# A change to a kernel

A Trainium2 kernel in raw Bass. Each change is traced through the code before it is run; then its result is given, and at the end why.

## The inputs

From the reference program:

~~~python
kernel_name = 'mk_conv_preact_d1_conv_nchw64_bc1bca'
_drawn_inputs = setup_inputs
def setup_inputs(seed: int = 0):
    np.random.seed(seed)
    _w = jnp.asarray
    def _rec_inputs():
        import jax
        import jax.numpy as jnp
        _gk = jax.random.key(seed)
        x = -7.109e-05 + 0.9999 * jax.random.normal(jax.random.fold_in(_gk, 1), (16, 64, 256, 256), jnp.float32)
        return x
    x = _rec_inputs()
    def _L0_conv_setup():
        import jax, jax.numpy as jnp
        import numpy as np
        EPS = 1e-08
        QMAX = 127.0
        def _act_quant(x):
            xc = jnp.clip(x, -8.0, 8.0)
            s = jnp.maximum(jnp.max(jnp.abs(jax.lax.stop_gradient(xc))), EPS) / QMAX
            x_int = jnp.clip(jnp.round(xc / s), -QMAX, QMAX)
            return xc + jax.lax.stop_gradient(x_int * s - xc)
        def _weight_quant(w):
            s = jnp.maximum(jnp.mean(jnp.abs(w), axis=(1, 2, 3), keepdims=True), EPS)
            w_q = jnp.clip(jnp.round(w / s), -1.0, 1.0)
            return w + jax.lax.stop_gradient(w_q * s - w)
        key = jax.random.key(seed)
        k1, k2 = jax.random.split(key)
        x = jax.random.normal(k1, (16, 64, 256, 256), dtype=jnp.float32)
        w = jax.random.normal(k2, (64, 64, 1, 1), dtype=jnp.float32) * np.sqrt(2.0 / 64.0)
        return {'x': x, 'weight': w}
    _L0_conv_all = _L0_conv_setup()
    _L0_conv_in = {k: v for k, v in _L0_conv_all.items() if k in ('weight', )}
    del _L0_conv_all
    return {
        "x": x,
        "L0_conv_weight": _L0_conv_in["weight"],
    }
def setup_inputs(seed=0):
    import zlib
    import numpy as np
    out = dict(_drawn_inputs(seed))
    spreads = {}
    factors = {}
    for name, (base, spread) in spreads.items():
        noise = np.random.default_rng([zlib.crc32(name.encode()), seed]).standard_normal(out[name].shape)
        drawn = base * np.exp(spread * noise) if base else spread * noise
        out[name] = jnp.asarray(drawn.astype(out[name].dtype))
    for name, factor in factors.items():
        out[name] = (out[name] * factor).astype(out[name].dtype)
    return out
~~~

## The kernel

This version passes the check below. Lines that stand in the diff are not repeated here, as marked.

~~~python
from contextlib import ExitStack
import concourse.bass as bass
from concourse import mybir
ALU = mybir.AluOpType
ACT = mybir.ActivationFunctionType
AX_X = mybir.AxisListType.X
F32 = mybir.dt.float32
BF16 = mybir.dt.bfloat16
I16 = mybir.dt.int16
P = 128
COLS = 4096
HALF = COLS // 2
KEPT = 5
RING1 = 7
RING2 = 8
SLOTS = RING1 + KEPT
TURN = 2 * RING1
PRE = 8
BANK = 512
GROUPS_NORM = 32
GN_EPS = 1e-5
QUANT_EPS = 1e-8
QMAX = 127.0
CLIP = 8.0
PIECES = 3
FOLD = PIECES * BANK
PLAIN = COLS - 2 * FOLD
def preact_quant_conv_kernel(nc: bass.Bass, x: bass.AP, weight: bass.AP, out: bass.AP):
    B, C, H, W = x.shape
    PIX = H * W
    CO = weight.shape[0]
    assert CO == C and 2 * C == P
    group_size = C // GROUPS_NORM * PIX
    TILES = B
    TC = C * PIX // (P * COLS)
    CHUNKS = TILES * TC
    N1 = CHUNKS - TC
    REST = TC - KEPT
    USES = REST + N1
# ... lines 40 to 45 stand in the diff
    BLOCK2 = BLOCK1 // TC
    OWN = P // TC
    assert GC == 4 and BLOCK1 == 32 and BLOCK2 == 4 and OWN == GC * BLOCK2
    assert PRE + TURNS * TURN == N1 and TURNS * KEPT_PART == KEPT * COLS and KEPT_PART % BANK == 0
    assert TC < EARLY <= 2 * TC and TC == RING2 and REST <= RING1
    flat = x.rearrange("b c h w -> (b c h w)")
    x_chunks = flat.rearrange("(k p f) -> k p f", p=P, f=COLS)
    x_rows = flat.rearrange("(t p c f) -> t c p f", p=P, c=TC, f=COLS)
    out_rows = out.rearrange("b c h w -> (b c h w)").rearrange("(t p c f) -> t c p f", p=P, c=TC, f=COLS)
    w_rows = weight.rearrange("o i a b -> o (i a b)")
    with ExitStack() as ctx:
        def sb(name, shape, dt=F32):
            return ctx.enter_context(nc.sbuf_tensor(name, shape, dt))
        def sem(name):
            return ctx.enter_context(nc.semaphore(name))
        ring = sb("ring", [P, SLOTS, COLS])
        halves = ring[:, :, :].rearrange("p s (h f) -> p (s h) f", h=2)
        kept_parts = ring[:, RING1:SLOTS, :].rearrange("p s f -> p (s f)").rearrange("p (t e) -> p t e", e=KEPT_PART)
        levels = sb("levels", [P, 2, HALF], I16)
        ints = levels[:, :, :].bitcast(BF16)
        shared = levels[:, :, :].rearrange("p h f -> p (h f)").bitcast(F32)
        folded = [shared[:, n * BANK:(n + 1) * BANK] for n in range(PIECES)]
        first_sums = sb("first_sums", [P, TC])
# ... lines 69 to 80 stand in the diff
        out_scale = sb("out_scale", [P, 1])
        w_small = sb("w_small", [P, 4])
        w_lhsT = sb("w_lhsT", [P, P], BF16)
        ident = sb("ident", [P, P])
# ... lines 85 to 91 stand in the diff
            taken[0] += cols
            assert taken[0] <= HALF
            return shared[:, taken[0] - cols:taken[0]]
        w_dup = small(C)
        w_below = small(C)
        w_half = small(C // 2).bitcast(BF16)
        w_tern = small(P // 2).bitcast(BF16)
        ident_bf = small(P // 2).bitcast(BF16)
        in_block1 = small(P // BLOCK1)
# ... lines 101 to 110 stand in the diff
        first_mean_ps = banks[:, 2, 0:1]
        w_ps = banks[:, 3, 0:P]
        pair_junk = product[:, 1, :]
# ... lines 114 to 121 stand in the diff
        masks_ready = sem("masks_ready")
        ident_ready = sem("ident_ready")
        matrices_ready = sem("matrices_ready")
        w_tern_ready = sem("w_tern_ready")
        w_transposed = sem("w_transposed")
        w_lhsT_ready = sem("w_lhsT_ready")
        kept_loaded = [sem(f"kept_loaded{c}") for c in range(KEPT)]
        first_summed = sem("first_summed")
        first_mean_made = sem("first_mean_made")
        first_mean_kept = sem("first_mean_kept")
        kept_squared = sem("kept_squared")
        first_merged = sem("first_merged")
        grouped = [sem(f"grouped{s}") for s in range(RING1)]
        x_folded = sem("x_folded")
        piece_summed = sem("piece_summed")
        part_made = sem("part_made")
        mean_kept = sem("mean_kept")
# ... lines 139 to 153 stand in the diff
        scaled = sem("scaled")
        clip_done = sem("clip_done")
        multiplied = sem("multiplied")
        combined = sem("combined")
        kept_stored = [sem(f"kept_stored{c}") for c in range(KEPT)]
        stored = [sem(f"stored{s}") for s in range(SLOTS)]
        def slot1(i):
            return (i + SHIFT) % RING1
        def loads1(i, t):
            first = [k for k in range(RING1) if slot1(k) == slot1(i)][0]
            return t * (16 * TURN // RING1) + 16 * ((i - first) // RING1 + 1)
        def slot2(t, c):
            if isinstance(t, int) and t * TC + c < EARLY:
# ... lines 167 to 172 stand in the diff
            return t + ((c - EARLY) // RING2 + 2)
        block = ctx.enter_context(nc.Block())
        @block.sync
        def _(sp):
            for c in range(KEPT):
                sp.dma_start(ring[:, RING1 + c, :], x_rows[0, c]).then_inc(kept_loaded[c], 16)
            for i in range(REST):
                sp.dma_start(ring[:, slot1(i), :], x_rows[0, KEPT + i]).then_inc(grouped[slot1(i)], 16)
            def load1(g, t):
                i = REST + g
                if i >= RING1:
                    sp.wait_ge(maxed, t * TURN + (i - RING1 + 1))
                sp.dma_start(ring[:, slot1(i), :], x_chunks[t * TURN + (TC + g)]).then_inc(grouped[slot1(i)], 16)
            for g in range(PRE):
                load1(g, 0)
            with sp.Fori(0, TURNS) as t:
                for g in range(PRE, PRE + TURN):
                    load1(g, t)
            def load2(t, c):
                s = slot2(t, c)
                m = t * TC + c
# ... lines 194 to 200 stand in the diff
            for c in range(KEPT, TC):
                load2(0, c)
            for c in range(TC):
                load2(1, c)
            with sp.Fori(2, TILES) as t:
# ... lines 206 to 212 stand in the diff
        @block.gpsimd
        def _(pool):
            pool.memset(own_chunk[:, :], 1.0).then_inc(filled, 1)
            pool.memset(in_block1, 1.0).then_inc(filled, 1)
            pool.memset(in_block2, 1.0).then_inc(filled, 1)
# ... lines 218 to 224 stand in the diff
            tables = [(own_chunk[:, :], OWN), (in_block1, BLOCK1), (in_block2, BLOCK2)]
            for table, width in tables:
                pool.affine_select(out=table, in_=table, compare_op=ALU.is_ge, fill=0.0, base=0,
                                   pattern=[[-width, P // width]], channel_multiplier=1).then_inc(masked, 1)
            pool.wait_ge(masked, 3)
            for table, width in tables:
                pool.affine_select(out=table, in_=table, compare_op=ALU.is_ge, fill=0.0, base=width - 1,
                                   pattern=[[width, P // width]], channel_multiplier=-1).then_inc(masks_ready, 1)
            def fold(g, t):
                i = REST + g
                chunk = ring[:, slot1(i), :]
                pool.wait_ge(grouped[slot1(i)], loads1(i, t))
                for n in range(PIECES):
                    if isinstance(t, int) and t == 0 and g == 0:
                        pool.wait_ge(first_summed, 1)
                    elif n + 1 < PIECES:
                        pool.wait_ge(piece_summed, t * (TURN * (PIECES - 1)) + ((g - 1) * (PIECES - 1) + n + 1))
                    else:
                        pool.wait_ge(part_made, t * TURN + g)
                    a = PLAIN + n * BANK
                    pool.tensor_tensor(folded[n], chunk[:, a:a + BANK], chunk[:, a + FOLD:a + FOLD + BANK],
                                       ALU.add).then_inc(x_folded, 1)
            for g in range(PRE):
                fold(g, 0)
            with pool.Fori(0, TURNS) as t:
                for g in range(PRE, PRE + TURN):
                    fold(g, t)
        @block.scalar
        def _(act):
            for h in range(2):
                act.dma_start(w_dup[h:P:2, :], w_rows).then_inc(w_loaded, 16)
            def close(g, t):
# ... lines 257 to 327 stand in the diff
            store(TILES - 1, TC - 1)
        @block.vector
        def _(dve):
            steps = [0]
            def then(instruction):
# ... lines 333 to 339 stand in the diff
                                    .broadcast_to([P, TC, GC, BLOCK2]),
                                    1.0, None, ALU.mult).then_inc(matrices_ready, 1)
            then(nc.vector.tensor_reduce(parity, ident[:, :].rearrange("p (i h) -> p h i", h=2), AX_X, ALU.add))
            dve.wait_ge(masks_ready, 3)
            for m, table, width in ((neg_mean1, in_block1, BLOCK1), (neg_mean2, in_block2, BLOCK2)):
                nc.vector.tensor_scalar(m[:, :].rearrange("p (q e) -> p q e", e=width),
                                        table.rearrange("p (q e) -> p q e", e=1).broadcast_to([P, P // width, width]),
                                        -1.0 / group_size, None, ALU.mult).then_inc(matrices_ready, 1)
            dve.wait_ge(w_loaded, 32)
            then(nc.vector.tensor_reduce(w_small[:, 0:1], w_dup, AX_X, ALU.add, apply_absolute_value=True))
            then(nc.vector.tensor_scalar(w_small[:, 1:2], w_small[:, 0:1], 1.0 / C, QUANT_EPS, ALU.mult, ALU.max))
            then(nc.vector.tensor_scalar(w_small[:, 2:3], w_small[:, 1:2], 0.5, None, ALU.mult))
            then(nc.vector.tensor_scalar(w_small[:, 3:4], w_small[:, 1:2], -0.5, None, ALU.mult))
            then(nc.vector.tensor_scalar(w_below, w_dup, w_small[:, 3:4], None, ALU.is_lt))
            then(nc.vector.scalar_tensor_tensor(w_half, w_dup, w_small[:, 2:3], w_below, ALU.is_gt, ALU.subtract))
            nc.vector.tensor_tensor(w_tern.rearrange("p (i h) -> p i h", h=2),
                                    w_half.rearrange("p (i h) -> p i h", h=1).broadcast_to([P, C, 2]),
                                    parity.rearrange("p (i h) -> p i h", i=1).broadcast_to([P, C, 2]),
                                    ALU.mult).then_inc(w_tern_ready, 1)
            dve.wait_ge(w_transposed, 1)
            nc.vector.tensor_copy(w_lhsT[:, :], w_ps).then_inc(w_lhsT_ready, 1)
            for c in range(TC):
                if c < KEPT:
                    s = RING1 + c
                    dve.wait_ge(kept_loaded[c], 16)
                else:
                    s = slot1(c - KEPT)
                    dve.wait_ge(grouped[s], loads1(c - KEPT, 0))
                then(nc.vector.scalar_tensor_tensor(pair_junk, halves[:, 2 * s, :], 0.0, halves[:, 2 * s + 1, :],
# ... lines 369 to 469 stand in the diff
                i = REST + g
                if not (isinstance(t, int) and t == 0 and g < 2):
                    pe.wait_ge(mean_kept, t * TURN + (g - 1))
                pe.wait_ge(grouped[slot1(i)], loads1(i, t))
                for n in range(PLAIN // BANK):
                    pe.matmul(parts_ps[g % 2], neg_mean1[:, :], ring[:, slot1(i), n * BANK:(n + 1) * BANK],
                              start=(n == 0), stop=False)
                for n in range(PIECES):
                    pe.wait_ge(x_folded, t * (TURN * PIECES) + (g * PIECES + n + 1))
                    pe.matmul(parts_ps[g % 2], neg_mean1[:, :], folded[n], start=False,
                              stop=(n + 1 == PIECES)).then_inc(piece_summed if n + 1 < PIECES else part_made, 1)
            pe.wait_ge(first_summed, 1)
# ... lines 482 to 514 stand in the diff
_OUTS = [((16, 64, 256, 256), 'float32')]
def kernel(**inputs):
    import numpy as _np
    import concourse.bacc as _bacc
    from concourse import mybir as _mybir
    from concourse.bass_utils import run_bass_kernel_spmd as _run
    nc = _bacc.Bacc("TRN2", target_bir_lowering=False, num_devices=1)
    arrays, args = {}, []
    for name in _INS:
        a = _np.ascontiguousarray(inputs[name])
        arrays[f"in_{name}_dram"] = a
        args.append(nc.dram_tensor(f"in_{name}_dram", a.shape, _mybir.dt.from_np(a.dtype), kind="ExternalInput").ap())
    for i, (shape, dtype) in enumerate(_OUTS):
        dt = _mybir.dt.from_np(_np.dtype(dtype))
        args.append(nc.dram_tensor(f"out_{i}_dram", shape, dt, kind="ExternalOutput").ap())
    preact_quant_conv_kernel(nc, *args)
    r = _run(nc, [arrays], core_ids=[0])
    return r.results[0]["out_0_dram"]
~~~

## The check

Each version is built for the chip and then run in the instruction-level simulator with its race detector on. The run must end, and the outputs must be finite and agree with the reference within bounds. A version can fail by a data race, a semaphore race, a deadlock, NaN or inf, wrong values, a read of memory that it has not written, or a refusal by the build. The simulator fills memory that was never written with NaN and refuses most reads of bytes that still belong to an earlier tile. The race detector takes semaphore waits and drains, with what follows from them, as order. Queue order serves between TensorE's matmuls and transposes, except in the row-tile case below; on another engine it does not order a compute instruction's write after an earlier compute instruction's read, whatever the distance. It also counts as data races, when nothing orders them, two engines on one PSUM bank and 32-partition quadrant, reads included; two matmuls from different row tiles of one tiling mode into one bank and quadrant; and two Pool instructions in which different Q7 cores both read or both write the same 16 partitions, the cores being counted from each operand's start partition. A wait on an engine's compute instruction covers its earlier compute instructions. Most reads of SBUF or PSUM bytes last written under another tensor's name are refused, padding included.

## Change 1, to the kernel above

~~~diff
--- before.py
+++ after.py
@@ -40,6 +40,9 @@
     TURNS = (N1 - PRE) // TURN
     SHIFT = (-(USES - RING1)) % RING1
     KEPT_PART = KEPT * COLS // TURNS
+    SOON = N1 + 1 - TURN
+    EXTRA = 2
+    HALVED = 2
     EARLY = min(SLOTS + KEPT, 2 * TC - 1)
     GC = P // (group_size // COLS)
     BLOCK1 = P // GC
@@ -69,12 +72,16 @@
         first_sum = sb("first_sum", [P, 1])
         first_sq_sums = sb("first_sq_sums", [P, REST + TURNS])
         first_sq_maxs = sb("first_sq_maxs", [P, REST + TURNS])
+        tail_sum = sb("tail_sum", [P, 1])
+        tail_max = sb("tail_max", [P, 1])
+        eps = sb("eps", [P, 1])
         group_stats = sb("group_stats", [P, 2, N1 + 1])
         square_sums = sb("square_sums", [P, N1 + 1])
         square_maxs = sb("square_maxs", [P, N1 + 1])
         largest = sb("largest", [P, 1])
-        peak = sb("peak", [1, 2])
+        largest_so_far = sb("largest_so_far", [P, 2])
         amax = sb("amax", [P, 8])
+        by_row = sb("by_row", [P, 2, TILES - 1, TC])
         row_stats = sb("row_stats", [P, 2, TILES])
         act_affine = sb("act_affine", [P, 2, TILES])
         tile_affine = sb("tile_affine", [P, 2, 2, 1])
@@ -85,7 +92,6 @@
         neg_mean1 = sb("neg_mean1", [P, P])
         neg_mean2 = sb("neg_mean2", [P, P])
         pick = sb("pick", [P, P])
-        ones_row = sb("ones_row", [1, P])
         own_chunk = sb("own_chunk", [P, TC])
         taken = [0]
         def small(cols):
@@ -101,10 +107,10 @@
         in_block2 = small(P // BLOCK2)
         heads1 = small(P // BLOCK1)
         parity = small(2)
+        taken[0] = FOLD
         var_eps = small(N1 + 1)
         std = small(N1 + 1)
         work = small(2 * (N1 + 1)).rearrange("p (s n) -> p s n", s=2)
-        by_row = small(2 * N1).rearrange("p (s t k) -> p s t k", s=2, k=TC)
         product = ctx.enter_context(nc.psum_tensor("product", [P, 2, HALF], F32))
         banks = product[:, :, :].rearrange("p h (b n) -> p (h b) n", n=BANK)
         parts_ps = [banks[:, b, :] for b in range(2)]
@@ -114,8 +120,7 @@
         kept_squares = product[:, :, :].rearrange("p h f -> p (h f)")[:, 2 * HALF - KEPT_PART:2 * HALF]
         var_ps = banks[:, 2, 0:N1 + 1]
         picked_ps = banks[:, 3, 0:2 * (N1 + 1)]
-        row_ps = banks[0:1, 0, 0:P]
-        peak_ps = banks[:, 1, 0:1]
+        row_ps = banks[:, 0, 0:P]
         w_loaded = sem("w_loaded")
         filled = sem("filled")
         masked = sem("masked")
@@ -139,15 +144,15 @@
         squared = sem("squared")
         maxed = sem("maxed")
         var_made = sem("var_made")
-        var_kept = sem("var_kept")
         std_guess = sem("std_guess")
         rows_maxed = sem("rows_maxed")
         row_turned = sem("row_turned")
         picked = sem("picked")
         peak_kept = sem("peak_kept")
-        peak_spread = sem("peak_spread")
         amax_guess = sem("amax_guess")
+        stats_ready = sem("stats_ready")
         quant_ready = sem("quant_ready")
+        affine_ready = sem("affine_ready")
         vec_step = sem("vec_step")
         loaded = [sem(f"loaded{s}") for s in range(SLOTS)]
         tile_affine_set = sem("tile_affine_set")
@@ -167,6 +172,8 @@
                 m = t * TC + c
                 return RING1 + m if m < KEPT else m - KEPT
             return (c - EARLY + 2 * TC) % RING2
+        def at_quarter(q):
+            return slice(q % 2 * (HALF // 2), (q % 2 + 1) * (HALF // 2))
         def uses2(t, c):
             if isinstance(t, int) and t * TC + c < EARLY:
                 return 1
@@ -194,7 +201,7 @@
                 if isinstance(t, int) and m < SLOTS:
                     sp.wait_ge(maxed, USES - SLOTS + m + 1)
                 elif isinstance(t, int) and m < EARLY:
-                    sp.wait_ge(kept_stored[m - SLOTS], 16)
+                    sp.wait_ge(kept_stored[m - SLOTS], 32 if m - SLOTS < HALVED else 16)
                 else:
                     sp.wait_ge(stored[s], 16 * (uses2(t, c) - 1))
                 sp.dma_start(ring[:, s, :], x_rows[t, c]).then_inc(loaded[s], 16)
@@ -206,7 +213,7 @@
                 for c in range(TC):
                     load2(t, c)
             for c in range(KEPT):
-                sp.wait_ge(kept_stored[c], 16)
+                sp.wait_ge(kept_stored[c], 32 if c < HALVED else 16)
             for s in range(RING1 + EARLY - SLOTS):
                 last = max(m for m in range(KEPT, CHUNKS) if slot2(m // TC, m % TC) == s)
                 sp.wait_ge(stored[s], 16 * uses2(last // TC, last % TC))
@@ -218,7 +225,8 @@
             pool.memset(heads1, 0.0).then_inc(filled, 1)
             pool.memset(ident[:, :], 0.0).then_inc(filled, 1)
             pool.memset(ident_bf, 0.0).then_inc(filled, 1)
-            pool.wait_ge(filled, 6)
+            pool.memset(eps[:, :], GN_EPS).then_inc(filled, 1)
+            pool.wait_ge(filled, 7)
             for m, width, n in ((ident[:, :], 1, P), (ident_bf, 1, P), (heads1, BLOCK1, P // BLOCK1)):
                 pool.affine_select(out=m, in_=m, compare_op=ALU.not_equal, fill=1.0, base=0,
                                    pattern=[[-width, n]], channel_multiplier=1).then_inc(ident_ready, 1)
@@ -257,71 +265,110 @@
                 k = t * TURN + g
                 act.wait_ge(part_made, k + 1)
                 nc.scalar.activation(parts_ps[g % 2], parts_ps[g % 2], ACT.Copy,
-                                     accum_out=group_stats[:, 0, bass.ds(k, 1)]).then_inc(mean_kept, 1)
+                                     accum_out=group_stats[:, 0, bass.ds(k + 1, 1)]).then_inc(mean_kept, 1)
             def squares(g, t):
                 k = t * TURN + g
                 chunk = ring[:, slot1(REST + g), :]
                 act.wait_ge(mean_kept, k + 1)
-                nc.scalar.activation(chunk, chunk, ACT.Square, bias=group_stats[:, 0, bass.ds(k, 1)],
-                                     accum_out=square_sums[:, bass.ds(k, 1)]).then_inc(squared, 1)
+                nc.scalar.activation(chunk, chunk, ACT.Square, bias=group_stats[:, 0, bass.ds(k + 1, 1)],
+                                     accum_out=square_sums[:, bass.ds(k + 1, 1)]).then_inc(squared, 1)
+            def squares_of_last():
+                act.wait_ge(mean_kept, N1)
+                for h, total in ((0, square_sums[:, N1:N1 + 1]), (1, tail_sum[:, :])):
+                    part = halves[:, 2 * slot1(USES - 1) + h, :]
+                    nc.scalar.activation(part, part, ACT.Square, bias=group_stats[:, 0, N1:N1 + 1],
+                                         accum_out=total).then_inc(squared, 1)
             def squares_of_rest(i):
                 chunk = ring[:, slot1(i), :]
                 act.wait_ge(first_mean_kept, 1)
-                nc.scalar.activation(chunk, chunk, ACT.Square, bias=group_stats[:, 0, N1:N1 + 1],
+                nc.scalar.activation(chunk, chunk, ACT.Square, bias=group_stats[:, 0, 0:1],
                                      accum_out=first_sq_sums[:, i:i + 1]).then_inc(squared, 1)
-            def squares_of_kept(t):
-                nc.scalar.activation(kept_squares, kept_parts[:, bass.ds(t, 1), :], ACT.Square,
-                                     bias=group_stats[:, 0, N1:N1 + 1],
-                                     accum_out=first_sq_sums[:, bass.ds(t + REST, 1)]).then_inc(kept_squared, 1)
-            def turn(t, last=False):
-                for g in range(PRE, PRE + TURN):
-                    if not (last and g + 1 == PRE + TURN):
-                        close(g + 1, t)
-                    squares(g, t)
-                    if g == PRE + 1:
-                        squares_of_kept(t)
+            def squares_of_kept(j):
+                nc.scalar.activation(kept_squares, kept_parts[:, bass.ds(j, 1), :], ACT.Square,
+                                     bias=group_stats[:, 0, 0:1],
+                                     accum_out=first_sq_sums[:, bass.ds(j + REST, 1)]).then_inc(kept_squared, 1)
+            def roots(n, first, cols):
+                act.wait_ge(var_made, n)
+                nc.scalar.activation(std[:, first:first + cols], var_ps[:, first:first + cols], ACT.Sqrt,
+                                     scale=-1.0, bias=eps[:, :]).then_inc(std_guess, 1)
+            act.wait_ge(filled, 7)
+            nc.scalar.activation(amax[:, 7:8], eps[:, :], ACT.Sqrt)
             for i in range(REST):
                 squares_of_rest(i)
             close(0, 0)
             for g in range(PRE):
                 close(g + 1, 0)
                 squares(g, 0)
+                if g == 1:
+                    squares_of_kept(0)
             with act.Fori(0, TURNS - 1) as t:
-                turn(t)
-            turn(TURNS - 1, last=True)
-            act.wait_ge(var_kept, 1)
-            nc.scalar.activation(std, var_eps, ACT.Sqrt).then_inc(std_guess, 1)
-            act.wait_ge(peak_spread, 1)
-            nc.scalar.activation(amax[:, 0:1], peak_ps, ACT.Sqrt).then_inc(amax_guess, 1)
+                for g in range(PRE, PRE + TURN):
+                    close(g + 1, t)
+                    squares(g, t)
+                    if g == PRE + 1:
+                        squares_of_kept(t + 1)
+            for g in range(PRE, PRE + TURN - 2):
+                close(g + 1, TURNS - 1)
+                squares(g, TURNS - 1)
+                if g == PRE + 4:
+                    roots(1, 0, SOON)
+            squares(PRE + TURN - 2, TURNS - 1)
+            close(PRE + TURN - 1, TURNS - 1)
+            squares_of_last()
+            roots(2, SOON, TURN)
+            act.wait_ge(peak_kept, 1)
+            nc.scalar.activation(amax[:, 1:2], amax[:, 0:1], ACT.Sqrt).then_inc(amax_guess, 1)
             act.wait_ge(quant_ready, 1)
             def store(t, c):
                 s = slot2(t, c)
                 done = kept_stored[c] if isinstance(t, int) and t == 0 and c < KEPT else stored[s]
-                act.wait_ge(combined, t * (2 * TC) + 2 * (c + 1))
+                act.wait_ge(combined, EXTRA + t * (2 * TC) + 2 * (c + 1))
                 act.dma_start(out_rows[t, c], ring[:, s, :]).then_inc(done, 16)
+            def store_half(c, h):
+                act.wait_ge(combined, 2 * (h + 1) if c == 0 else EXTRA + 2 * c + (h + 1))
+                act.dma_start(out_rows[0, c][:, h * HALF:(h + 1) * HALF],
+                              halves[:, 2 * slot2(0, c) + h, :]).then_inc(kept_stored[c], 16)
+            act.wait_ge(kept_loaded[0], 16)
+            for q in range(4):
+                nc.scalar.activation(levels[:, q // 2, at_quarter(q)], halves[:, 2 * slot2(0, 0) + q // 2, at_quarter(q)],
+                                     ACT.Identity, bias=act_affine[:, 1, 0:1],
+                                     scale=act_affine[:, 0, 0:1]).then_inc(scaled, 1)
+            store_half(0, 0)
+            for c in range(1, TC):
+                s = slot2(0, c)
+                if c < KEPT:
+                    act.wait_ge(kept_loaded[c], 16)
+                else:
+                    act.wait_ge(loaded[s], 16)
+                for h in range(2):
+                    act.wait_ge(multiplied, EXTRA + (2 * c + h - 1))
+                    nc.scalar.activation(levels[:, h, :], halves[:, 2 * s + h, :], ACT.Identity,
+                                         bias=act_affine[:, 1, 0:1], scale=act_affine[:, 0, 0:1]).then_inc(scaled, 1)
+                    if c == 1:
+                        store_half(h, 1 - h)
+                    elif c == 2 and h == 0:
+                        store_half(1, 1)
+                if c > 2:
+                    store(0, c - 1)
+            act.wait_ge(affine_ready, 1)
             def row_tile(t):
                 for c in range(TC):
                     a = c // (TC // 2)
                     if c % (TC // 2) == 0:
                         nc.scalar.activation(tile_affine[:, a, :, :], act_affine[:, :, bass.ds(t, 1)],
                                              ACT.Copy).then_inc(tile_affine_set, 1)
-                        act.wait_ge(tile_affine_set, t * 2 + (a + 1))
+                        act.wait_ge(tile_affine_set, t * 2 + (a - 1))
                     s = slot2(t, c)
-                    if isinstance(t, int) and t == 0 and c < KEPT:
-                        act.wait_ge(kept_loaded[c], 16)
-                    else:
-                        act.wait_ge(loaded[s], 16 * uses2(t, c))
+                    act.wait_ge(loaded[s], 16 * uses2(t, c))
                     for h in range(2):
-                        if not (isinstance(t, int) and t == 0 and c == 0):
-                            act.wait_ge(multiplied, t * (2 * TC) + (2 * c + h - 1))
+                        act.wait_ge(multiplied, t * (2 * TC) + (EXTRA + 2 * c + h - 1))
                         nc.scalar.activation(levels[:, h, :], halves[:, 2 * s + h, :], ACT.Identity,
                                              bias=tile_affine[:, a, 1, :],
                                              scale=tile_affine[:, a, 0, :]).then_inc(scaled, 1)
                     if c > 0:
                         store(t, c - 1)
-                    elif not (isinstance(t, int) and t == 0):
+                    else:
                         store(t - 1, TC - 1)
-            row_tile(0)
             row_tile(1)
             with act.Fori(2, TILES) as t:
                 row_tile(t)
@@ -333,7 +380,6 @@
                 steps[0] += 1
                 instruction.then_inc(vec_step, 1)
                 dve.wait_ge(vec_step, steps[0])
-            nc.vector.memset(ones_row[:, :], 1.0).then_inc(matrices_ready, 1)
             dve.wait_ge(ident_ready, 3)
             nc.vector.tensor_scalar(pick[:, :].rearrange("p (k j e) -> p k j e", k=TC, j=GC),
                                     heads1.rearrange("p (k j e) -> p k j e", k=1, e=1)
@@ -369,101 +415,129 @@
                                                     ALU.add, ALU.add, accum_out=first_sums[:, c:c + 1]))
             nc.vector.tensor_reduce(first_sum[:, :], first_sums[:, :], AX_X, ALU.add).then_inc(first_summed, 1)
             dve.wait_ge(first_mean_made, 1)
-            nc.vector.tensor_copy(group_stats[:, 0, N1:N1 + 1], first_mean_ps).then_inc(first_mean_kept, 1)
+            nc.vector.tensor_copy(group_stats[:, 0, 0:1], first_mean_ps).then_inc(first_mean_kept, 1)
             def maxima(g, t):
                 k = t * TURN + g
                 dve.wait_ge(squared, k + (REST + 1))
-                nc.vector.tensor_reduce(square_maxs[:, bass.ds(k, 1)], ring[:, slot1(REST + g), :], AX_X,
+                nc.vector.tensor_reduce(square_maxs[:, bass.ds(k + 1, 1)], ring[:, slot1(REST + g), :], AX_X,
                                         ALU.max).then_inc(maxed, 1)
             def maxima_of_rest(i):
                 dve.wait_ge(squared, i + 1)
                 nc.vector.tensor_reduce(first_sq_maxs[:, i:i + 1], ring[:, slot1(i), :], AX_X,
                                         ALU.max).then_inc(maxed, 1)
-            def maxima_of_kept(t):
-                dve.wait_ge(kept_squared, t + 1)
-                return nc.vector.tensor_reduce(first_sq_maxs[:, bass.ds(t + REST, 1)], kept_squares, AX_X, ALU.max)
-            def merge_first():
-                nc.vector.tensor_reduce(square_sums[:, N1:N1 + 1], first_sq_sums[:, :], AX_X,
-                                        ALU.add).then_inc(first_merged, 1)
-                then(nc.vector.tensor_reduce(square_maxs[:, N1:N1 + 1], first_sq_maxs[:, :], AX_X, ALU.max))
-            def turn(t, last=False):
-                for g in range(PRE, PRE + TURN):
-                    if last and g + 1 == PRE + TURN:
-                        dve.wait_ge(var_made, 1)
-                        nc.vector.tensor_scalar(var_eps, var_ps, -1.0, GN_EPS,
-                                                ALU.mult, ALU.add).then_inc(var_kept, 1)
-                    maxima(g, t)
-                    if g == PRE + 1:
-                        if last:
-                            then(maxima_of_kept(t))
-                            merge_first()
-                        else:
-                            maxima_of_kept(t)
+            def maxima_of_kept(j):
+                dve.wait_ge(kept_squared, j + 1)
+                return nc.vector.tensor_reduce(first_sq_maxs[:, bass.ds(j + REST, 1)], kept_squares, AX_X, ALU.max)
+            half_rstd = group_stats[:, 1, :]
+            rstd_square = work[:, 1, :]
+            def statistics(n, first, cols):
+                at = slice(first, first + cols)
+                dve.wait_ge(std_guess, n)
+                then(nc.vector.tensor_scalar(var_eps[:, at], var_ps[:, at], -1.0, GN_EPS, ALU.mult, ALU.add))
+                then(nc.vector.reciprocal(work[:, 0, at], std[:, at]))
+                then(nc.vector.tensor_tensor(work[:, 1, at], work[:, 0, at], var_eps[:, at], ALU.mult))
+                then(nc.vector.tensor_tensor(work[:, 0, at], work[:, 1, at], std[:, at], ALU.add))
+                then(nc.vector.reciprocal(half_rstd[:, at], work[:, 0, at]))
+                nc.vector.tensor_tensor(rstd_square[:, at], half_rstd[:, at], half_rstd[:, at],
+                                        ALU.mult).then_inc(stats_ready, 1)
+                dve.wait_ge(stats_ready, n)
+            def largest_of(n, first, cols):
+                at = slice(first, first + cols)
+                then(nc.vector.tensor_tensor(work[:, 0, at], square_maxs[:, at], rstd_square[:, at], ALU.mult))
+                then(nc.vector.tensor_reduce(largest_so_far[:, n:n + 1], work[:, 0, at], AX_X, ALU.max))
             for i in range(REST):
                 maxima_of_rest(i)
             for g in range(PRE):
                 maxima(g, 0)
+                if g == 1:
+                    maxima_of_kept(0)
             with dve.Fori(0, TURNS - 1) as t:
-                turn(t)
-            turn(TURNS - 1, last=True)
-            half_rstd = group_stats[:, 1, :]
-            dve.wait_ge(std_guess, 1)
-            then(nc.vector.reciprocal(work[:, 0, :], std))
-            then(nc.vector.tensor_tensor(work[:, 1, :], work[:, 0, :], var_eps, ALU.mult))
-            then(nc.vector.tensor_tensor(work[:, 0, :], work[:, 1, :], std, ALU.add))
-            then(nc.vector.reciprocal(half_rstd, work[:, 0, :]))
+                for g in range(PRE, PRE + TURN):
+                    maxima(g, t)
+                    if g == PRE + 1:
+                        maxima_of_kept(t + 1)
+            for g in range(PRE, PRE + TURN - 1):
+                maxima(g, TURNS - 1)
+                if g == PRE:
+                    nc.vector.tensor_reduce(square_sums[:, 0:1], first_sq_sums[:, :], AX_X,
+                                            ALU.add).then_inc(first_merged, 1)
+                    then(nc.vector.tensor_reduce(square_maxs[:, 0:1], first_sq_maxs[:, :], AX_X, ALU.max))
+                elif g == PRE + 6:
+                    statistics(1, 0, SOON)
+                    largest_of(0, 0, SOON)
+            last_slot = slot1(USES - 1)
+            dve.wait_ge(squared, USES)
+            then(nc.vector.tensor_reduce(square_maxs[:, N1:N1 + 1], halves[:, 2 * last_slot, :], AX_X, ALU.max))
+            dve.wait_ge(squared, USES + 1)
+            statistics(2, SOON, TURN)
+            largest_of(1, SOON, TURN)
+            then(nc.vector.tensor_reduce(largest_so_far[:, 0:1], largest_so_far[:, :], AX_X, ALU.max))
+            nc.vector.tensor_reduce(tail_max[:, :], halves[:, 2 * last_slot + 1, :], AX_X, ALU.max).then_inc(maxed, 1)
             dve.wait_ge(maxed, USES)
-            then(nc.vector.tensor_tensor(work[:, 0, :], square_maxs[:, :], half_rstd, ALU.mult))
-            then(nc.vector.tensor_tensor(work[:, 1, :], work[:, 0, :], half_rstd, ALU.mult))
-            nc.vector.tensor_reduce(largest[:, :], work[:, 1, :], AX_X, ALU.max).then_inc(rows_maxed, 1)
-            dve.wait_ge(row_turned, 1)
-            then(nc.vector.tensor_reduce(peak[:, 0:1], row_ps, AX_X, ALU.max))
-            then(nc.vector.tensor_scalar(peak[:, 0:1], peak[:, 0:1], 4.0, CLIP * CLIP, ALU.mult, ALU.min))
-            nc.vector.tensor_scalar(peak[:, 1:2], peak[:, 0:1], QUANT_EPS * QUANT_EPS, None,
-                                    ALU.max).then_inc(peak_kept, 1)
+            nc.vector.scalar_tensor_tensor(largest[:, :], tail_max[:, :], rstd_square[:, N1:N1 + 1],
+                                           largest_so_far[:, 0:1], ALU.mult, ALU.max).then_inc(rows_maxed, 1)
             own = own_chunk[:, :].rearrange("p (t k) -> p t k", t=1).broadcast_to([P, TILES - 1, TC])
             dve.wait_ge(picked, 1)
-            for i in range(2):
-                at = picked_ps[:, i * (N1 + 1):i * (N1 + 1) + N1].rearrange("p (t k) -> p t k", k=TC)
-                then(nc.vector.tensor_tensor(by_row[:, i, :, :], at, own, ALU.mult))
-            then(nc.vector.tensor_reduce(row_stats[:, :, 1:TILES], by_row, AX_X, ALU.add))
-            then(nc.vector.tensor_copy(row_stats[:, :, 0:1], group_stats[:, :, N1:N1 + 1]))
+            def own_rows(i):
+                at = picked_ps[:, i * (N1 + 1) + 1:(i + 1) * (N1 + 1)].rearrange("p (t k) -> p t k", k=TC)
+                return nc.vector.tensor_tensor(by_row[:, i, :, :], at, own, ALU.mult)
+            own_rows(0)
+            dve.wait_ge(row_turned, 1)
+            then(nc.vector.tensor_reduce(amax[:, 2:3], row_ps, AX_X, ALU.max))
+            nc.vector.tensor_scalar(amax[:, 0:1], amax[:, 2:3], 0.25 * CLIP * CLIP, 0.25 * QUANT_EPS * QUANT_EPS,
+                                    ALU.min, ALU.max).then_inc(peak_kept, 1)
+            then(own_rows(1))
+            dve.wait_ge(peak_kept, 1)
             dve.wait_ge(amax_guess, 1)
-            then(nc.vector.reciprocal(amax[:, 1:2], amax[:, 0:1]))
-            then(nc.vector.tensor_tensor(amax[:, 2:3], amax[:, 1:2], peak_ps, ALU.mult))
-            then(nc.vector.tensor_tensor(amax[:, 3:4], amax[:, 2:3], amax[:, 0:1], ALU.add))
-            then(nc.vector.reciprocal(amax[:, 4:5], amax[:, 3:4]))
-            then(nc.vector.tensor_scalar(amax[:, 5:6], amax[:, 4:5], 4.0 * QMAX, None, ALU.mult))
-            then(nc.vector.tensor_scalar(act_affine[:, 0, :], row_stats[:, 1, :], amax[:, 5:6], None, ALU.mult))
-            then(nc.vector.tensor_tensor(act_affine[:, 1, :], act_affine[:, 0, :], row_stats[:, 0, :], ALU.mult))
-            nc.vector.tensor_scalar(out_scale[:, :], amax[:, 3:4], 0.5 / QMAX, w_small[:, 1:2],
-                                    ALU.mult, ALU.mult).then_inc(quant_ready, 1)
-            dve.wait_ge(quant_ready, 1)
-            def quantise(h, u):
+            then(nc.vector.reciprocal(amax[:, 3:4], amax[:, 1:2]))
+            then(nc.vector.scalar_tensor_tensor(amax[:, 4:5], amax[:, 3:4], amax[:, 0:1], amax[:, 1:2],
+                                                ALU.mult, ALU.add))
+            then(nc.vector.reciprocal(amax[:, 5:6], amax[:, 4:5]))
+            then(nc.vector.tensor_scalar(act_affine[:, 0, 0:1], half_rstd[:, 0:1], amax[:, 5:6], 2.0 * QMAX,
+                                         ALU.mult, ALU.mult))
+            nc.vector.tensor_tensor(act_affine[:, 1, 0:1], act_affine[:, 0, 0:1], group_stats[:, 0, 0:1],
+                                    ALU.mult).then_inc(quant_ready, 1)
+            then(nc.vector.tensor_scalar(out_scale[:, :], amax[:, 4:5], 1.0 / QMAX, w_small[:, 1:2],
+                                         ALU.mult, ALU.mult))
+            def affine_of_rest():
+                then(nc.vector.tensor_reduce(row_stats[:, :, 1:TILES], by_row[:, :, :, :], AX_X, ALU.add))
+                then(nc.vector.tensor_scalar(act_affine[:, 0, 1:TILES], row_stats[:, 1, 1:TILES], amax[:, 5:6], 2.0 * QMAX,
+                                             ALU.mult, ALU.mult))
+                nc.vector.tensor_tensor(act_affine[:, 1, 1:TILES], act_affine[:, 0, 1:TILES], row_stats[:, 0, 1:TILES],
+                                        ALU.mult).then_inc(affine_ready, 1)
+            def quantise(h, u, at=slice(0, HALF)):
                 dve.wait_ge(scaled, u + 1)
-                nc.vector.tensor_scalar(ints[:, h, :], levels[:, h, :], QMAX, -QMAX,
+                nc.vector.tensor_scalar(ints[:, h, at], levels[:, h, at], QMAX, -QMAX,
                                         ALU.min, ALU.max).then_inc(clip_done, 1)
-            def combine(s, h, u):
+            def combine(s, h, u, at=slice(0, HALF)):
                 dve.wait_ge(multiplied, u + 1)
-                part = halves[:, 2 * s + h, :]
-                nc.vector.scalar_tensor_tensor(part, product[:, h, :], out_scale[:, :], part,
+                part = halves[:, 2 * s + h, at]
+                nc.vector.scalar_tensor_tensor(part, product[:, h, at], out_scale[:, :], part,
                                                ALU.mult, ALU.add).then_inc(combined, 1)
-            quantise(0, 0)
-            def row_tile(t, last=False):
-                for c in range(TC):
+            quantise(0, 0, at_quarter(0))
+            for q in range(4):
+                if q < 3:
+                    quantise((q + 1) // 2, q + 1, at_quarter(q + 1))
+                else:
+                    quantise(0, 4)
+                combine(slot2(0, 0), q // 2, q, at_quarter(q))
+            def row_tile(t, first=0, last=False):
+                for c in range(first, TC):
                     for h in range(2):
-                        u = t * (2 * TC) + (2 * c + h)
+                        u = t * (2 * TC) + (EXTRA + 2 * c + h)
                         if not (last and c + 1 == TC and h == 1):
                             quantise(1 - h, u + 1)
                         combine(slot2(t, c), h, u)
-            row_tile(0)
+                    if isinstance(t, int) and t == 0 and c == 3:
+                        affine_of_rest()
+            row_tile(0, first=1)
             row_tile(1)
             with dve.Fori(2, TILES - 1) as t:
                 row_tile(t)
             row_tile(TILES - 1, last=True)
         @block.tensor
         def _(pe):
-            pe.wait_ge(matrices_ready, 4)
+            pe.wait_ge(matrices_ready, 3)
             pe.wait_ge(w_tern_ready, 1)
             pe.matmul(w_ps, w_tern, ident_bf, start=True, stop=True).then_inc(w_transposed, 1)
             def part(g, t):
@@ -482,33 +556,43 @@
             pe.matmul(first_mean_ps, neg_mean2[:, :], first_sum[:, :], start=True, stop=True).then_inc(first_mean_made, 1)
             for g in range(PRE):
                 part(g, 0)
-            with pe.Fori(0, TURNS) as t:
+            with pe.Fori(0, TURNS - 1) as t:
                 for g in range(PRE, PRE + TURN):
                     part(g, t)
-            pe.wait_ge(first_merged, 1)
-            pe.matmul(var_ps[:, N1:N1 + 1], neg_mean2[:, :], square_sums[:, N1:N1 + 1], start=True, stop=True)
-            pe.wait_ge(squared, USES)
-            pe.matmul(var_ps[:, 0:N1], neg_mean1[:, :], square_sums[:, 0:N1], start=True, stop=True).then_inc(var_made, 1)
-            pe.wait_ge(rows_maxed, 1)
-            pe.matmul(row_ps, largest[:, :], ident[:, :], start=True, stop=True).then_inc(row_turned, 1)
+            for g in range(PRE, PRE + TURN):
+                part(g, TURNS - 1)
+                if g == PRE + 3:
+                    pe.wait_ge(first_merged, 1)
+                    pe.matmul(var_ps[:, 0:1], neg_mean2[:, :], square_sums[:, 0:1], start=True, stop=True)
+                    pe.wait_ge(squared, REST + SOON - 1)
+                    pe.matmul(var_ps[:, 1:SOON], neg_mean1[:, :], square_sums[:, 1:SOON],
+                              start=True, stop=True).then_inc(var_made, 1)
+            pe.wait_ge(stats_ready, 1)
+            pe.wait_ge(squared, USES + 1)
+            pe.matmul(var_ps[:, SOON:N1 + 1], neg_mean1[:, :], square_sums[:, SOON:N1 + 1], start=True, stop=False)
+            pe.matmul(var_ps[:, N1:N1 + 1], neg_mean1[:, :], tail_sum[:, :], start=False, stop=True).then_inc(var_made, 1)
+            pe.wait_ge(stats_ready, 2)
             pe.matmul(picked_ps, pick[:, :], group_stats[:, :, :].rearrange("p s n -> p (s n)"),
                       start=True, stop=True).then_inc(picked, 1)
-            pe.wait_ge(peak_kept, 1)
-            pe.matmul(peak_ps, ones_row[:, :], peak[:, 1:2], start=True, stop=True).then_inc(peak_spread, 1)
+            pe.wait_ge(rows_maxed, 1)
+            pe.matmul(row_ps, largest[:, :].broadcast_to([P, P]), ident[:, :], start=True, stop=True).then_inc(row_turned, 1)
             pe.wait_ge(w_lhsT_ready, 1)
-            pe.wait_ge(quant_ready, 1)
-            def row_tile(t):
-                for c in range(TC):
+            def unit(u, h, first, cols, used):
+                pe.wait_ge(clip_done, u + 1)
+                if used is not None:
+                    pe.wait_ge(combined, used)
+                for n in range(first, first + cols):
+                    mm = pe.matmul(product[:, h, n * BANK:(n + 1) * BANK], w_lhsT[:, :],
+                                   ints[:, h, n * BANK:(n + 1) * BANK], start=True, stop=True)
+                mm.then_inc(multiplied, 1)
+            for q in range(4):
+                unit(q, q // 2, q % 2 * 2, 2, None)
+            def row_tile(t, first=0):
+                for c in range(first, TC):
                     for h in range(2):
-                        u = t * (2 * TC) + (2 * c + h)
-                        pe.wait_ge(clip_done, u + 1)
-                        if not (isinstance(t, int) and t == 0 and c == 0):
-                            pe.wait_ge(combined, u - 1)
-                        for n in range(HALF // BANK):
-                            mm = pe.matmul(product[:, h, n * BANK:(n + 1) * BANK], w_lhsT[:, :],
-                                           ints[:, h, n * BANK:(n + 1) * BANK], start=True, stop=True)
-                        mm.then_inc(multiplied, 1)
-            row_tile(0)
+                        u = t * (2 * TC) + (EXTRA + 2 * c + h)
+                        unit(u, h, 0, HALF // BANK, u - 1)
+            row_tile(0, first=1)
             with pe.Fori(1, TILES) as t:
                 row_tile(t)
 _INS = ['x', 'L0_conv_weight']
~~~

### Trace

1. The diff in order.
- Constants: SOON=107, EXTRA=2, HALVED=2.
- SBUF: adds `tail_sum`, `tail_max`, `eps`, `largest_so_far`, `by_row`; drops `peak`, `ones_row`. `taken[0] = FOLD` moves `var_eps`, `std`, `work`.
- PSUM: `row_ps` takes all partitions of bank 0; `peak_ps` goes.
- Semaphores: `stats_ready`, `affine_ready` in; `var_kept`, `peak_spread` out; `filled` to 7; `matrices_ready` to 3.
- sync: `kept_stored` waits of 32 for c<2.
- scalar: columns shift to k+1, kept squares one turn earlier, last chunk in halves, two `roots`, quartered chunk 0, half stores, new `tile_affine_set` count.
- vector: split statistics, new amax chain, `affine_of_rest`, quartered start.
- tensor: last turn unrolled, split variance, broadcast row matmul, `unit`.

2. Numbers: TC=8, N1=120, REST=3, USES=123, TURNS=8, KEPT_PART=2560, SHIFT=3, EARLY=15. `small` ends at 1536+121+121+242=2020, under 2048. `folded` covers 0..1535, so early statistics do not touch live folds. SBUF bytes: ring 196608, levels 8192, four F32 [P,P] matrices (ident, neg_mean1, neg_mean2, pick) 2048, w_lhsT 256, group_stats 968, square sums and maxima 968, by_row 960, row_stats and act_affine 256, small tensors about 250: near 210500. The Trainium skill's SBUF page gives about 208 KiB = 212992. It fits, with some room for padding.

3. Kept squares. j=0 follows squares(1,0), and j=t+1 for t=0..6 gives 1..7, all eight. Can j=1 overwrite `kept_squares` before DVE read j=0? ACT's squares(9,0) needs the load of i=12, which waits `maxed` >= 6. Increment 6 is maxima(2,0) (three rests, then g=0,1,2), issued after `maxima_of_kept(0)`; the wait covers earlier DVE work. For a middle turn t, the load demands 14t+6, while the read of kept j=t precedes increment 14t. Closed. Bank 3 held `w_ps`, which DVE copied before `first_mean_kept`.

4. First merge. DVE reads `first_sq_maxs` after maxima k=106. The last writer is kept 7 at t=6, after k=93. The squared wait for k=106 rests on a load behind `maxed` 103, which is k=99. Ordered. `first_sq_sums` is covered by `kept_squared` 8 and `squared`.

5. First variance batch. PE after part k=109 waits `first_merged`, then `squared` 109, which is k=105; columns 1..106 are k=0..105. Can PE and ACT wait on each other? ACT needs part 107 for squares(106), and DVE merges after that; PE has already issued 109. `roots(1, 0, SOON)` comes after close k=111, whose parts PE issues after the variance matmul. DVE's statistics come after k=112, later than the ACT root. No cycle. The load wait for k=109 is `maxed` 106, an earlier chunk.

6. Bank 2. ACT reads it after `var_made`; DVE after `std_guess`; PE's second batch waits `stats_ready` 1, incremented after DVE's read, and DVE followed ACT. No collision. Parts use banks 0 and 1.

7. The end of pass 1. The loop gives close up to k=118 and squares up to k=117; then squares 118, close 119, both halves. `squared` is 3+119=122, then 123 and 124. DVE waits 123 for the first half and 124 for the rest; PE waits 124. `tail_max` makes `maxed` 3+119+1=123. Load m of pass 2 waits 112+m and replaces i=111+m; m=11 waits 123, slot 6, the slot of i=122. Matches.

8. Second variance batch: columns 107..120 with start=True, stop=False, then column 120 start=False with `tail_sum`. Do the open columns or cleared bits hurt? By the Trainium skill's PSUM page the start clears bits, not data, over the bank, and the second matmul adds where the bit is set; `last_mm` has no effect and a synchronised mid-group read is allowed. Columns 0..106 were consumed already. Sums are right.

9. Scale algebra. `half_rstd`=rstd/2, so `row_ps` maximum is amax²/4, clamped to 16 and 0.25e-16. The root gives amax/2; `amax[:,4]` = (amax²/4)/guess+guess = amax. Scale is rstd/2·2·127/amax; `out_scale` is amax/127·w. The last chunk's first half enters through `square_maxs[:,120]`, the tail through `scalar_tensor_tensor`. Column 0 is tile 0, and `picked_ps` at i*121+1 takes the 120 others. Correct.

10. Row matmul: lhsT is `largest` with column step 0, so every output partition holds largest[n]. Bank 0 was last read by ACT for k=118; `rows_maxed` follows. `picked_ps` in bank 3 waits `stats_ready` 2, after all kept reads. DVE reads bank 3 while PE writes bank 0: different banks.
- RAW on DVE: `tail_max` by `maxed`, `amax[:,0]` by `peak_kept`, the rest by `then`. own_rows(0) is covered by later `then` waits before the `by_row` reduce.

11. Removal of PE's `quant_ready` wait. Unit 0 writes banks 0,1 after `clip_done` 1, which DVE issues after reading `row_ps` and `picked_ps`. Closed. ACT's quarters over `work` and `std` wait `quant_ready`, after the last DVE use.

12. Chunk 0. Units 0..3, then c=1,h=0 is u=EXTRA+2+0=4.
- ACT u=4 waits `multiplied` 3 (needs 2 for half 0); u=5 waits 4, exact; u=6 waits 5, exact.
- PE u=4 waits `combined` 3 (needs 2); u=5 waits 4, exact.
- Stall? ACT store_half(0,0) needs combined 2, before DVE's quantise(0,4). store_half(0,1) needs 4; DVE gets there after scaled 5, already given. store_half(1,0) needs 5, after scaled 6, issued before it. store_half(1,1) needs 6, behind quantise 6 whose scaled 7 precedes it. store(0,2) needs 8, behind scaled 9 of c=3. All proceed.
- Tile 1 begins at u=18 after 17; ACT waits 17, the completion of u=16.

13. Stores. Chunks 0 and 1 give 32, others 16; loads m=12,13,14 wait 32,32,16 on kept 0,1,2, slots 7,8,9. The final waits match.

14. Affine. ACT reads only column 0 through chunk 7 while DVE writes 1..15: disjoint. `affine_ready` precedes tile 1. `tile_affine_set` wait is 2t+a-1: t=1 gives 1,2; t=15 gives 29,30, the true counts. Overwriting tile_affine half a is behind `multiplied` counts from the earlier tile.

15. Setup. `filled` has seven memsets. `matrices_ready` is raised by pick and two means, three. `eps` is read after filled 7. The dummy root writes `amax[:,7:8]`, which no one reads.

16. No fault was found. The riskiest new access is kept square j=1 over bytes DVE may be reading, closed by `sp.wait_ge(maxed, t * TURN + (i - RING1 + 1))` at 6. The residual risk is the partly unstopped accumulation group of step 8. The forecast is a pass.

Verdict before the run: it passes the check (chance of passing: 88 in 100).

### Result

The version passed the check. It also gave the right result on a Trainium2 chip.

## Why change 1 passed

A near version failed with a data race:

~~~text
PsumBankConflict: PSUM bank conflict (core 0): PE WRITE(product) and the earlier DVE READ(product) both use PSUM bank 2, partitions 0-31, and nothing orders them: the earlier instruction is DVE instruction #149 and engine PE is only synchronized with DVE instructions through #148.
Prior Instruction I-1410 : DVE TensorScalarPtr wait:S[var_made]>=1 out=[dt.float32@levels_set+1536:[[2048, 128], [1, 107]]] in=[dt.float32@product_set+1024:[[4096, 128], [1, 107]], -1, 0.00001] op0=AluOpType.mult reverse0=False op1=AluOpType.add reverse1=False apply_transpose=False is_tensor_scalar_addr=False is_scalar_tensor_tensor=False is_tensor_tensor_scan=False negate_second_output=False 
[cut]
~~~

From that version to this one:

~~~diff
--- before.py
+++ after.py
@@ -433,7 +433,6 @@
             def statistics(n, first, cols):
                 at = slice(first, first + cols)
-                dve.wait_ge(var_made, n)
-                nc.vector.tensor_scalar(var_eps[:, at], var_ps[:, at], -1.0, GN_EPS, ALU.mult, ALU.add)
                 dve.wait_ge(std_guess, n)
+                then(nc.vector.tensor_scalar(var_eps[:, at], var_ps[:, at], -1.0, GN_EPS, ALU.mult, ALU.add))
                 then(nc.vector.reciprocal(work[:, 0, at], std[:, at]))
                 then(nc.vector.tensor_tensor(work[:, 1, at], work[:, 0, at], var_eps[:, at], ALU.mult))
@@ -569,4 +568,5 @@
                     pe.matmul(var_ps[:, 1:SOON], neg_mean1[:, :], square_sums[:, 1:SOON],
                               start=True, stop=True).then_inc(var_made, 1)
+            pe.wait_ge(stats_ready, 1)
             pe.wait_ge(squared, USES + 1)
             pe.matmul(var_ps[:, SOON:N1 + 1], neg_mean1[:, :], square_sums[:, SOON:N1 + 1], start=True, stop=False)
~~~

The easiest place to break is PSUM bank 2. `var_ps` is now written in two batches while ACT and DVE read the first. The first batch fills columns 0 to 106; the second writes columns 107 to 120 of the same bank. Disjoint columns give no protection: by the check's rule, and by the Trainium skill's PSUM page, the unit is the bank and 32-partition quadrant.

In this version DVE reads columns 0 to 106 only after `dve.wait_ge(std_guess, n)`, so ACT's root has finished its own read. DVE raises `stats_ready` later, and `pe.wait_ge(stats_ready, 1)` stands before the second batch.

The near version lacked that PE wait. Its `pe.wait_ge(squared, USES + 1)` orders PE behind ACT, not behind DVE's read. The message names this read: DVE #149, 107 columns at `product_set+1024`, with PE synchronized only through #148. The message cuts off the PE instruction; it is likely the matmul into `var_ps[:, SOON:N1 + 1]`.

That version's `statistics` also waited only for `var_made` before its read, as ACT's root does. For the first batch DVE was still behind the root, since `maxima` of k=112 waits for `squared` 116, which ACT raises after `roots(1, 0, SOON)`. For the second batch nothing ordered the two, so both engines could read bank 2 at once. Moving it behind `std_guess` closes that second pair, which the message does not name (near version's pair: not run to a report).

The trace in hindsight. The forecast was right. Step 6 decided it: it names all three engines on bank 2 and closes them with `std_guess` and `stats_ready`, the exact lines that separate this version from the near one. The words "the rest by `then`" in step 10 are too broad: the read of `rstd_square` in `largest_of` is ordered by `dve.wait_ge(stats_ready, n)`. Step 16 ranks the kept squares of step 3 as the riskiest access, while the near version's run shows bank 2 failing once its wait is gone; the count in step 3 (read before `maxed` 6, load waits for 6) still recounts correctly. The simulator pass and the chip result settle the doubt of step 8 about the `stop=False` matmul followed by `start=False` on column 120, and the space sum of step 2. No step rested on left-out lines.

To carry over. When one PSUM result is split into batches that share a bank, check that the later matmul waits for every engine's read of the earlier batch, and that two reading engines are ordered with each other, even where the columns are disjoint.
